# A change to a kernel

A Trainium2 kernel in raw Bass for eight cores. Each change is traced through the code before it is run; then its result is given, and at the end why.

## The inputs

The reference program's inputs, by name, type and shape, before any split over the cores:

~~~text
L0_attn_a_hidden_states: float32 [8, 4096, 1024]
L0_attn_a_Wq: float32 [1024, 1024]
L0_attn_a_Wk: float32 [1024, 1024]
L0_attn_a_Wv: float32 [1024, 1024]
L0_attn_a_Wo: float32 [1024, 1024]
L0_attn_b_maa_x: float32 [1024]
L0_attn_b_maa_w: float32 [1024]
L0_attn_b_maa_k: float32 [1024]
L0_attn_b_maa_v: float32 [1024]
L0_attn_b_maa_r: float32 [1024]
L0_attn_b_maa_g: float32 [1024]
L0_attn_b_maa_w1: float32 [1024, 160]
L0_attn_b_maa_w2: float32 [5, 32, 1024]
L0_attn_b_Wr: float32 [1024, 1024]
L0_attn_b_Wk: float32 [1024, 1024]
L0_attn_b_Wv: float32 [1024, 1024]
L0_attn_b_Wo: float32 [1024, 1024]
L0_attn_b_gate_w1: float32 [1024, 64]
L0_attn_b_gate_w2: float32 [64, 1024]
L0_attn_b_time_decay: float32 [1024]
L0_attn_b_decay_w1: float32 [1024, 64]
L0_attn_b_decay_w2: float32 [64, 1024]
L0_attn_b_u: float32 [16, 64]
L0_attn_b_ln_g: float32 [1024]
L0_attn_b_ln_b: float32 [1024]
L0_ffn_slot_init: float32 [64, 1024]
L0_ffn_w1: float32 [2048, 512]
L0_ffn_b1: float32 [512]
L0_ffn_w2: float32 [512, 64]
L0_ffn_b2: float32 [64]
L0_ffn_tau: float32 [1]
L0_ffn_Wih: float32 [3072, 1024]
L0_ffn_Whh: float32 [3072, 1024]
L0_ffn_bih: float32 [3072]
L0_ffn_bhh: float32 [3072]
L0_ffn_wq: float32 [1024, 256]
L0_ffn_bq: float32 [256]
L0_ffn_wk: float32 [1024, 256]
L0_ffn_bk: float32 [256]
L0_ffn_wv: float32 [1024, 1024]
L0_ffn_bv: float32 [1024]
L0_ffn_ln_g: float32 [1024]
L0_ffn_ln_b: float32 [1024]
L0_ffn_wvp: float32 [1024, 1024]
L0_ffn_bvp: float32 [1024]
L0_ffn_wo: float32 [1024, 1024]
L0_ffn_bo: float32 [1024]
~~~

## The kernel

This version passes the check below. Parts that the changes do not touch are left out, as marked.

~~~python
import contextlib
import itertools
import numpy as np
import ml_dtypes
import concourse.bass as bass
import concourse.mybir as mybir
from concourse.bass_utils import run_bass_kernel_spmd
F32 = mybir.dt.float32
BF16 = mybir.dt.bfloat16
AF = mybir.ActivationFunctionType
ALU = mybir.AluOpType
AX = mybir.AxisListType
BF = ml_dtypes.bfloat16
T, D, NH, HD = 4096, 1024, 16, 64
# ... lines 15 to 25 left out
def prep_host(inputs):
# ... lines 27 to 41 left out
    sh["fbihc"] = _halves(g["L0_ffn_bih"])
# ... lines 43 to 90 left out
    u16 = np.zeros((D, NH), np.float32)
    for h in range(NH):
        u16[h * HD:(h + 1) * HD, h] = u[h]
    sh["bU16"] = np.ascontiguousarray(u16.reshape(NDC, 128, NH))
# ... lines 95 to 116 left out
class Ctx:
# ... lines 118 to 128 left out
    def inc(self, instr, name, k=1):
        instr.then_inc(self.sem[name], k)
        self.c[name] += k
        return self.c[name]
    def wait(self, eng, name, v=None):
# ... lines 134 to 147 left out
        self.on("vector", f)
        return self.c["DV"]
    def gpsync(self):
        def f(gp):
# ... lines 152 to 158 stand in the diff
        tgt = base + 5
        self.c["BAR"] = tgt
        snap = {n: self.c[n] for n in dma_sems}
        dummy = self.dummy
        def body(eng, en):
# ... lines 164 to 170 stand in the diff
            eng.wait_ge(sem, tgt)
        for en in ("tensor", "vector", "scalar", "gpsimd", "sync"):
            self.on(en, lambda eng, en=en: body(eng, en))
class Ev:
    def __init__(self, ctx, name, keys, step=1):
# ... lines 176 to 179 left out
        self.keys = list(keys)
        base = ctx.c[name]
        self.at = {k: base + (i + 1) * step for i, k in enumerate(self.keys)}
        ctx.c[name] = base + len(self.keys) * step
        self.n = 0
    def inc(self, instr, key):
        assert self.keys[self.n] == key, (self.keys[self.n], key)
        self.n += 1
        instr.then_inc(self.sem, self.step)
    def wait_ge(self, eng, key):
        eng.wait_ge(self.sem, self.at[key])
    def closed(self):
        assert self.n == len(self.keys), (self.sem, self.n, len(self.keys))
class Ahead:
    def __init__(self, ctx, stack, slot, half):
        sb = lambda n, shp, dt: ctx.sb("n_" + n, shp, dt, stack=stack)
        self.w2 = sb("w2", (128, 4, 64), BF16)
# ... lines 197 to 209 left out
        self.w1a = w[:, 0:4096].rearrange("p (a o) -> p a o", o=512)
        self.w1b = w[:, 4096:8192].rearrange("p (a o) -> p a o", o=512)
        self.e = {k: Ev(ctx, "n_" + k, range(n), 16)
                  for k, n in (("s", 1), ("w2", 1), ("w1a", 1), ("w1b", 1), ("b", 4))}
        self.x = [Ev(ctx, f"n_x{i}", range(i, 8, 4), 16) for i in range(4)]
        self.v = Ev(ctx, "n_v", ["abs", "tau0", "tau", "stau", "b2"])
class Later:
    def __init__(self, ctx, slot, half):
        self.half = half
        w = slot[:].rearrange("p a b -> p (a b)")
        self.w1a = w[:, 0:4096].rearrange("p (a o) -> p a o", o=512)
        self.e = {"w1a": Ev(ctx, "n_2w1a", [0], 16)}
        self.x = [Ev(ctx, f"n_2x{i}", [4 + i], 16) for i in range(2)]
def build(nc, sh):
    es = contextlib.ExitStack()
    blk = None
    dram = {}
    x0 = nc.dram_tensor("x0", [T, D], F32, kind="ExternalInput").ap()
    for nm, arr in sh.items():
        dt = BF16 if arr.dtype == BF else F32
        dram[nm] = nc.dram_tensor(nm, list(arr.shape), dt, kind="ExternalInput").ap()
    out = nc.dram_tensor("out", [T, D], F32, kind="ExternalOutput").ap()
    x1d = nc.dram_tensor("x1d", [T, D], F32, kind="Internal").ap()
    x2d = nc.dram_tensor("x2d", [T, D], F32, kind="Internal").ap()
# ... lines 234 to 237 left out
    x3d = nc.dram_tensor("x3d", [T, D], F32, kind="Internal").ap()
    blk = es.enter_context(nc.Block())
    ctx = Ctx(nc, blk, es)
    ctx.dummy = None
# ... lines 242 to 245 left out
    xout = sb("xout", (128, BT, 1024), F32)
# ... lines 247 to 258 left out
    def load_consts():
        n = 4 * 16
        ctx.c["LDM"] += n
        def f(sync):
            for dst, src in ((maskA, "maskA"),
# ... lines 264 to 266 left out
                sync.dma_start(out=dst[:], in_=dram[src][:, :]).then_inc(
                    ctx.sem["LDM"], 16)
        return f
    def emit_attn_a(x_in, x_out, nx, consts):
# ... lines 271 to 281 left out
        rs = sb("ars", (128, 4), F32, stack=asc)
# ... lines 283 to 286 left out
        xr = [xout[:, 0, :], xout[:, 1, :]]
# ... lines 288 to 297 left out
        order = {s: i for i, s in enumerate(steps)}
# ... lines 299 to 343 left out
        e_w = {k: [Ev(ctx, f"gld{2 * i + h}", [0], 16) for h in range(2)]
               for i, k in enumerate("qkvo")}
        e_x = [Ev(ctx, f"x{i}", range(i, 32, 4), 16) for i in range(4)]
        e_xr = [Ev(ctx, f"xr{i}", range(i, 32, 2), 16) for i in range(2)]
        e_st = [Ev(ctx, f"st{i}", range(i, 32, 2), 16) for i in range(2)]
# ... lines 349 to 351 left out
        e_rs = Ev(ctx, "pool_LR", range(36))
# ... lines 353 to 497 left out
        def dve(v):
# ... lines 499 to 509 left out
            def norm(g):
                e_rs.wait_ge(v, g)
                e_nm.inc(v.tensor_scalar(htok[:, g % 4, :], xin[:, g % 4, :],
                                         mv[:, g % 4, 0:1], rs[:, g % 4:g % 4 + 1],
                                         ALU.subtract, ALU.mult), g)
            def evict(u):
                ps = psF[uidx[u] % 2]
                kind = u[0]
                if kind == "WO":
                    b, tt, h = u[1], u[2], u[3]
                    g = 4 * b + tt
                    if h == 0:
                        e_xr[g % 2].wait_ge(v, g)
                        if g >= 2:
                            e_st[g % 2].wait_ge(v, g - 2)
# ... lines 525 to 549 left out
                elif kind == "PS":
                    nx.v.inc(v.tensor_copy(staub[:], ps[:, 8:9]), "stau")
                    ins = v.tensor_scalar(nx.smb[:], ps[:, 0:8], 1.0 / 64, None,
                                          ALU.mult)
                elif kind == "PB":
                    nx.v.wait_ge(v, "stau")
                    nx.v.inc(v.tensor_tensor(
                        b2s[:], b2s[:], staub[:, 0:1].broadcast_to([128, 64]),
                        ALU.mult), "b2")
                    ins = v.tensor_tensor(b1p[:], ps[:, 0:4], nx.b1t[:], ALU.add)
                else:
                    ins = v.tensor_tensor(xo[g % 2][:, h * 512:(h + 1) * 512],
                                          ps[:], xr[g % 2][:, h * 512:(h + 1) * 512],
                                          ALU.add)
                e_fe.inc(ins, u)
            def mask(g):
# ... lines 566 to 571 left out
                e_mk.inc(v.tensor_tensor(d, d, mb, ALU.mult), g)
            def onorm(g, par):
# ... lines 574 to 580 left out
                e_on.inc(v.tensor_tensor(
                    Otok[b % 2][:, :, 64 * h:64 * h + 64], o[:, :, 0:64],
                    rz[:, par, :].unsqueeze(2).broadcast_to([128, 4, 64]),
                    ALU.mult), (g, par))
# ... lines 585 to 605 left out
            for s in steps:
                b, p, k = s
                g = 8 * b + p
                if s == (NBLK - 1, 0, 0):
                    nx.e["b"].wait_ge(v, 3)
                    nx.v.inc(v.scalar_tensor_tensor(
                        nx.tau[0:1, 1:2], nx.tau[0:1, 0:1], -1.0,
                        nx.tau[0:1, 0:1], ALU.mult, ALU.max), "abs")
# ... lines 614 to 636 left out
        def pool(gp):
# ... lines 638 to 641 left out
            def weight(g):
                for k, w, src, h in wts.get(g, []):
                    cs = slice(h * 512, (h + 1) * 512)
                    e_w[k][h].inc(gp.dma_start(
                        out=w[:, :, cs],
                        in_=dram[src][:, cs].rearrange("(dc p) o -> p dc o", p=128)),
# ... lines 648 to 652 left out
            for i, piece, g in work:
# ... lines 654 to 661 left out
                if g == 8:
                    nx.e["s"].inc(gp.dma_start(out=S0b[0:64, :], in_=dram["fslot"][:, :]), 0)
                    nx.e["w2"].inc(gp.dma_start(
                        out=nx.w2[:], in_=dram["fw2"].rearrange("(oc p) s -> p oc s", p=128)),
                        0)
                if g == 32:
                    e_fill.wait_ge(gp, ("Q", NBLK - 1, 7))
                    for key, dst in (("w1b", nx.w1b), ("w1a", nx.w1a)):
                        nx.e[key].inc(gp.dma_start(
                            out=dst, in_=dram["f" + key].rearrange(
                                "(dc p) o -> p dc o", p=128)), 0)
                e_mv.wait_ge(gp, g)
                e_ve.inc(gp.tensor_scalar(ve[:, g % 4:g % 4 + 1],
                                          mv[:, g % 4, 1:2], 1e-5, None, ALU.add), g)
                e_ve.wait_ge(gp, g)
# ... lines 677 to 682 stand in the diff
            def ldx(g):
                if g >= 4:
                    e_nm.wait_ge(s_, g - 4)
                if g < 32:
                    e_x[g % 4].inc(s_.dma_start(
                        out=xin[:, g % 4, :], in_=x_in[g * 128:(g + 1) * 128, :]), g)
                else:
                    nx.x[g % 4].inc(s_.dma_start(
                        out=xin[:, g % 4, :],
                        in_=x_out[(g - 32) * 128:(g - 31) * 128, :]), g - 32)
            def ldr(g):
                if g >= 2:
                    e_fe.wait_ge(s_, ("WO", (g - 2) // 4, (g - 2) % 4, 1))
                e_xr[g % 2].inc(s_.dma_start(out=xr[g % 2],
                                             in_=x_in[g * 128:(g + 1) * 128, :]), g)
            def st(g):
                e_fe.wait_ge(s_, ("WO", g // 4, g % 4, 1))
                e_st[g % 2].inc(s_.dma_start(out=x_out[g * 128:(g + 1) * 128, :],
# ... lines 701 to 708 left out
            consts(s_)
# ... lines 710 to 713 left out
            for i, (dst, src) in enumerate(((nx.b1t[:], dram["fb1"][:, :]),
# ... lines 715 to 717 left out
                nx.e["b"].inc(s_.dma_start(out=dst, in_=src), i)
# ... lines 719 to 726 left out
            for u in tail:
                if u[0] == "WO" and u[3] == 1:
                    g = 4 * u[1] + u[2]
# ... lines 730 to 737 stand in the diff
        blk.gpsimd(pool)
        blk.sync(sp)
        for e in ([e_bn, e_mv, e_ve, e_rs, e_nm, e_fill, e_fe, e_sc, e_ex, e_mk,
                   e_pv, e_rc, e_on] + e_x + e_xr + e_st
# ... lines 742 to 748 stand in the diff
        hfe = [hfeat, fsb("hf1", (128, NDC, BLK), BF16)]
        htok2 = fsb("htok2", (128, BT, 1024), BF16)
        xo2 = xout[:, 0:2, :].rearrange("p a b -> p (a b)").bitcast(BF16)
# ... lines 752 to 754 left out
        hts = ht4 + hts + xo4 if first else \
# ... lines 756 to 766 left out
        w2 = nx.w2 if first else fsb("w2", (128, 4, 64), BF16)
        Wx = [fsb(f"Wx{i}", (128, NDC, 1024), BF16) for i in range(3)]
        sT = nx.sT if first else fsb("sT", (128, 8, 64), BF16)
# ... lines 770 to 772 left out
        rs = fsb("rs", (128, 2), F32)
# ... lines 774 to 785 left out
        if first:
            bhb = xout[0:1, 2:4, :].rearrange("p a b -> p (a b)").bitcast(BF16)
            hst = [aT[:, 3072 - i * 1024:4096 - i * 1024].bitcast(F32)
# ... lines 789 to 798 left out
        w1a = w0[:, 0:4096].rearrange("p (a o) -> p a o", o=512)
# ... lines 800 to 815 left out
        def around(b):
# ... lines 817 to 819 left out
            return [
                ("GM", b, 0), ("LS", n[1]), ("LR", n[1]), ("TA", b - 1),
# ... lines 822 to 824 left out
                ("GM", b, 2), ("LS", n[2]), ("LR", n[2]), ("TB", b - 1),
                ("LT", n[1]),
                ("GM", b, 3), ("LS", n[3]), ("LN", n[2]), ("LR", n[3]),
                ("LN", n[3]),
                ("LT", n[2]), ("LS", m0), ("LR", m0),
# ... lines 830 to 834 left out
        order = []
        for b in range(-2, NBLK + 1):
            for t in around(b):
                lim = 32 if t[0] in ("LS", "LR", "LN", "LT", "SI") else NBLK
                if t[0] == "H" and not (first and 3 <= b <= 5):
                    continue
                if t[0] in ("LS", "LR", "LN") and t[1] < 4:
# ... lines 842 to 849 left out
        g_lr = ev("pool_LR", of("LR"))
        e_ve = ev("ve", of("LR") + ["mid"])
        e_bn = ev("bn", of("LS"))
        e_lg = ev("lg", of("TA"))
# ... lines 854 to 857 left out
        e_x = [ev(f"x{i}", range(i + (8 if first or i < 2 else 4), 32, 4), 16) for i in range(4)]
        if not first:
# ... lines 860 to 874 left out
            e_st = ev("st0", range(32), 16)
        wparts = {"1": 0 if first else 1, "qk": 2, "v": 1, "vp": 1, "o": 1}
        e_w = {k: ev(f"gld{i}", range(n), 16)
               for i, (k, n) in enumerate(wparts.items())}
# ... lines 879 to 881 left out
        if first:
# ... lines 883 to 885 left out
            e_hl = [ev(f"xr{i}", [i], 16) for i in range(2)]
# ... lines 887 to 895 left out
        mg = ev("mid_g", ["rs"])
# ... lines 897 to 900 left out
        if not first:
# ... lines 902 to 904 left out
        def pe(t):
            def tr(ps, src, n):
                for dc in range(NDC):
                    mm = t.transpose(ps[:, dc * n:(dc + 1) * n],
                                     src[:, dc * 128:(dc + 1) * 128],
                                     identb[0:n, 0:n])
                return mm
            for tok in order:
# ... lines 913 to 940 left out
                elif k == "GM":
                    b, oc = tok[1], tok[2]
                    i = gidx[tok]
                    if i >= 2:
                        u = fF[i - 2]
                        if u[0] == "H":
                            d_["H"].wait_ge(t, u)
# ... lines 948 to 959 stand in the diff
                                      hfe[b % 2][:, dc, :],
                                      start=(dc == 0), stop=(dc == NDC - 1))
                    p_["GM"].inc(mm, tok)
# ... lines 963 to 968 stand in the diff
                        for oc in range(4):
                            mm = t.matmul(psL[:, tt * 64:(tt + 1) * 64],
                                          Gf[:, oc, tt * 128:(tt + 1) * 128],
                                          w2[:, oc, :], start=(oc == 0),
# ... lines 973 to 1012 left out
            def tr4(ps, src):
                for c in range(4):
                    mm = t.transpose(ps[:, c * 128:(c + 1) * 128],
                                     src[:, c * 128:(c + 1) * 128], identb[:])
# ... lines 1017 to 1030 left out
            for i, key in ((0, "gr"), (2, "gn"), (1, "gz")):
                e_wih[i].wait_ge(t, 0)
                if key == "gz":
                    mvv.wait_ge(t, "gr")
                mp.inc(rows64(psF[i % 2] if i < 2 else psC[:, 512:1024], slots,
                              Wih[i]), key)
# ... lines 1037 to 1040 left out
            for j, key in ((0, "q"), (1, "k")):
# ... lines 1042 to 1047 left out
                mp.inc(mm, key)
# ... lines 1049 to 1083 left out
            if first:
# ... lines 1085 to 1096 left out
        def act(a):
# ... lines 1098 to 1136 left out
            if first:
                return
            for g in range(32):
                p2v.wait_ge(a, (g, 1))
                e_st.inc(a.dma_start(out=x_out[g * 128:(g + 1) * 128, :],
                                     in_=xs[g]), g)
        def dve(v):
            def vt(ins, key):
                mvv.inc(ins, key)
                mvv.wait_ge(v, key)
            for tok in order:
                k = tok[0]
                if k == "LS":
                    g = tok[1]
                    if g < (8 if first else 6):
# ... lines 1152 to 1159 left out
                elif k == "LN":
# ... lines 1161 to 1163 left out
                    g_lr.wait_ge(v, ("LR", g))
                    d_["LN"].inc(v.tensor_scalar(
                        hts[g % 12], xt[g % 4], mv[:, g % 2, 0:1],
                        rs[:, g % 2:g % 2 + 1], ALU.subtract, ALU.mult), tok)
                elif k == "TA":
# ... lines 1169 to 1172 left out
                    e_lg.inc(v.scalar_tensor_tensor(
                        lgt[:], psL[:, 0:256].rearrange("p (a s) -> p a s", s=64),
                        staub[:, 0:1], b2s[:].unsqueeze(1).broadcast_to([128, 4, 64]),
                        ALU.mult, ALU.add), tok)
                    e_lg.wait_ge(v, tok)
# ... lines 1178 to 1188 left out
                elif k == "TB":
# ... lines 1190 to 1192 left out
                    for tt in range(BT):
                        ins = v.scalar_tensor_tensor(
                            lgt[:, tt, :], mr[:, tt, :], -1.0e38, ex[:, tt, :],
                            ALU.is_lt, ALU.mult, accum_out=sm[:, tt:tt + 1])
# ... lines 1197 to 1200 left out
                    d_["TB"].inc(v.tensor_tensor(
                        alpha[:, 4 * b:4 * b + 4, :], lgt[:],
                        rc[:].unsqueeze(2).broadcast_to([128, 4, 64]), ALU.mult),
                        tok)
                elif k == "AT":
                    b = tok[1]
                    if first and b in (4, 6):
# ... lines 1208 to 1211 left out
                elif k == "H":
# ... lines 1213 to 1215 left out
                    if j < 2:
                        e_hl[j].wait_ge(v, j)
                        ins = v.tensor_tensor(hst[j], ps[:], hst[j], ALU.add)
                    else:
                        e_hs[0].wait_ge(v, 0)
                        ins = v.tensor_copy(hst[0], ps[:])
# ... lines 1222 to 1229 left out
            vt(v.tensor_scalar(sib, psC[:, 0:512], sst[:, 1:2], None, ALU.mult), "si")
# ... lines 1231 to 1239 left out
            vt(v.tensor_tensor(T1, Cr, Hn, ALU.mult), "rn")
# ... lines 1241 to 1247 left out
            vt(v.tensor_tensor(T2, Cz, T2, ALU.mult), "z*")
# ... lines 1249 to 1254 left out
            for j, key in ((0, "q"), (1, "k")):
                mp.wait_ge(v, key)
                mvv.inc(v.tensor_tensor(
# ... lines 1258 to 1260 left out
                    ALU.add), key)
# ... lines 1262 to 1265 left out
            vt(v.tensor_scalar(sst[0:64, 3:4], sst[0:64, 2:3], -0.0625, None,
                               ALU.mult), "nmax")
            ma.wait_ge(v, "exp")
            vt(v.reciprocal(sst[0:64, 5:6], sst[0:64, 4:5]), "arec")
            vt(v.tensor_scalar(at[:], ae[:].unsqueeze(1).broadcast_to([64, 2, 64]),
                               sst[0:64, 5:6], None, ALU.mult), "atb")
# ... lines 1272 to 1277 left out
            vt(v.scalar_tensor_tensor(sst[:, 7:8], sst[:, 6:7], sst[:, 6:7],
                                      sst[:, 7:8], ALU.mult, ALU.add), "ms")
            mp.wait_ge(v, "ms")
            vt(v.tensor_scalar(sst[:, 8:10], psE[:, 0:2], 0.5, None, ALU.mult), "mean")
            vt(v.scalar_tensor_tensor(sst[:, 10:11], sst[:, 8:9], sst[:, 8:9],
                                      sst[:, 9:10], ALU.mult, ALU.subtract), "nvar")
            mg.wait_ge(v, "rs")
            vt(v.tensor_scalar(T2, T1, sst[:, 8:9], rs[:, 0:1],
                               ALU.subtract, ALU.mult), "n")
            e_w["ln"].wait_ge(v, 1)
            vt(v.tensor_tensor(T1, T2, lng, ALU.mult), "g")
# ... lines 1289 to 1301 left out
            if first:
# ... lines 1303 to 1312 left out
        def pool(gp):
            gp.memset(mhalf[:], -0.5)
            def rows(src):
                return src.rearrange("(dc p) o -> p dc o", p=128)
            if not first:
                e_w["1"].inc(gp.dma_start(
                    out=w2[:],
                    in_=dram["fw2"].rearrange("(oc p) s -> p oc s", p=128)), 0)
            else:
                e_0["bh"].inc(gp.dma_start(out=bhb[:, 0:3072], in_=dram["fbhh"][:, :]), 0)
                for i in range(3):
                    e_whh[i].inc(gp.dma_start(
                        out=Wih[i][:],
                        in_=rows(dram["fWhhT"][:, i * 1024:(i + 1) * 1024])), 0)
            calls = [(e_w["v"], 0, wv_[:], nx.half["fwv"][:, :]),
                     (e_w["vp"], 0, wvp_[:], nx.half["fwvp"][:, :]),
                     (e_w["o"], 0, wo_[:], nx.half["fwo"][:, :])]
            if not first:
# ... lines 1331 to 1336 left out
            for tok in order:
                if tok[0] == "LR":
# ... lines 1339 to 1344 left out
                    g_lr.inc(gp.tensor_tensor(rs[:, g % 2:g % 2 + 1],
                                              ve[:, g % 2:g % 2 + 1], mhalf[:],
                                              ALU.pow), tok)
                    for e, n, dst, src in itertools.islice(calls, 1):
                        e.inc(gp.dma_start(out=dst, in_=rows(src)), n)
# ... lines 1350 to 1355 left out
            if first:
                for j, key, last in ((1, "k", "gr"), (2, "r", "gz"), (3, "o", "gz")):
                    mp.wait_ge(gp, last)
                    bw_pre[key].inc(gp.dma_start(
                        out=W[j][:], in_=rows(dram["bW" + key])), 0)
            mvv.wait_ge(gp, "nvar")
            e_ve.inc(gp.tensor_scalar(ve[:, 0:1], sst[:, 10:11], -1.0, 1e-5,
# ... lines 1363 to 1375 stand in the diff
            e_w["b"].inc(s_.dma_start(out=bq[:, 2:4], in_=dram["fbk"][:, :]), 1)
            e_w["b"].inc(s_.dma_start(out=bvp[:], in_=dram["fbvp"][:, :]), 2)
            def ldy(gs):
                for g in gs:
                    e_y[grp[g]].inc(s_.dma_start(
                        out=xs[g], in_=x_in[g * 128:(g + 1) * 128, :]), g)
            for tok in order:
                if tok[0] == "LN" and tok[1] + 4 < 32:
                    ldx(tok[1] + 4)
                    if not first and tok[1] == 27:
# ... lines 1386 to 1396 stand in the diff
            if first:
                e_hs[0].wait_ge(s_, 2)
                e_hs[1].wait_ge(s_, 1)
            p_["GM"].wait_ge(s_, ("GM", NBLK - 2, 3))
            if not first:
                p_["SI"].wait_ge(s_, ("SI", 23))
                ldy(groups[1])
            for i, (dst, src) in enumerate(((Cr, ghd[:, 0:512]),
                                            (Cz, ghd[:, 512:1024]),
                                            (Cn, dram["fbihc"][:, 1024:1536]),
                                            (Hn, ghd[:, 1024:1536]))):
                e_w["ca"].inc(s_.dma_start(out=dst, in_=src), i)
            p_["GM"].wait_ge(s_, ("GM", NBLK - 1, 3))
            for i, (dst, src) in enumerate(((S0f[0:64, :], dram["fslot"][:, 0:512]),
# ... lines 1411 to 1413 left out
                e_w["bc"].inc(s_.dma_start(out=dst, in_=src), i)
            for i, (dst, src) in enumerate(((lng, "flngc"), (lnb, "flnbc"))):
                e_w["ln"].inc(s_.dma_start(out=dst, in_=dram[src][:, :]), i)
            if not first:
# ... lines 1418 to 1421 left out
            if first:
                for g in range(2):
                    bw_pre["x"][g].inc(s_.dma_start(
                        out=xt[g], in_=x_in[g * 128:(g + 1) * 128, :]), g)
# ... lines 1426 to 1428 left out
            for key, n in (("gr", 5), ("gn", 6), ("gz", 7), ("k", 8), ("v", 9),
                           ("sv1", 10)):
                mp.wait_ge(s_, key)
                ldy(groups[n])
            e_st.wait_ge(s_, 31)
# ... lines 1434 to 1439 left out
    def emit_attn_b(x_in, x_mid, x_out, bw_pre, nx):
# ... lines 1441 to 1450 left out
        gw2, dw2 = gd2[0:64, :], gd2[64:128, :]
        gwo = bsb("gwo", (64, 1024), BF16)
        dw1 = bsb("dw1", (128, 8, 64), BF16)
        u16 = bsb("u16", (128, 8, 16), BF16)
# ... lines 1455 to 1477 left out
        S = bsb("S", (128, 8, 64), F32)
# ... lines 1479 to 1485 left out
        rs = bsb("rs", (128, 2), F32)
# ... lines 1487 to 1496 left out
        xr = [xin[:, 2, :], xin[:, 3, :]]
        ysq = xout[:, 0, :]
# ... lines 1499 to 1501 left out
        yg = htok[:, 2, :]
# ... lines 1503 to 1510 left out
        def around(n, eng):
            c = 2 * n
            return {
# ... lines 1514 to 1565 left out
                "pool": [
                    ("MX", n, 2, 0), ("MX", n, 2, 1), ("RS", c), ("SA", c + 1),
                    ("MX", n + 1, 0, 0), ("DV", c + 1), ("MX", n + 1, 0, 1),
                    ("MX", n + 1, 0, 2), ("MX", n + 1, 0, 3), ("RS", c + 1),
                    ("MX", n + 1, 1, 0), ("MX", n + 1, 1, 1), ("LR", c + 5),
                    ("MX", n + 1, 1, 2), ("MX", n + 1, 1, 3), ("AL", n + 1),
                    ("RK", c + 2), ("XX", n + 2), ("LR", c + 6), ("SA", c + 2),
# ... lines 1573 to 1579 left out
        by_tile = {"LT", "LS", "LR", "LN", "WO", "ST", "P2", "S2"}
        by_chunk = {"W", "Y", "SQ", "E", "SA", "SU", "SB", "RD", "RS", "YN", "G",
# ... lines 1582 to 1588 left out
        pool_k = ("LR", "XX", "MX", "AL", "RK", "DV", "SA", "RS")
        kinds_of = {"pe": pe_k, "act": act_k, "dve": dve_k, "pool": pool_k,
                    "sp": ("S2", "LN", "ST")}
        def listed(eng):
            order = []
            for n in range(-5, NB2 + 5):
                for t in around(n, eng):
                    lim = 32 if t[0] in by_tile or t[0] in by_chunk else NB2
                    if t[0] in ("LS", "LR", "LN"):
# ... lines 1598 to 1602 left out
        order = {e: listed(e) for e in kinds_of}
# ... lines 1604 to 1623 left out
        def mix_done(eng, n, pr):
            ts = [t for t in of("pool", "MX") if t[1:3] == (n, pr) and not hyb(t)]
            if ts:
                g_["MX"].wait_ge(eng, ts[-1])
# ... lines 1628 to 1642 left out
        def mm_free(eng, tok):
            i = mxi[tok]
            if i >= 2:
                u = mxs[i - 2]
                (d_ma if hyb(u) else g_["MX"]).wait_ge(eng, u)
# ... lines 1648 to 1653 left out
        g_ = {k: Ev(ctx, "pool_" + k, [t for t in of("pool", k)
# ... lines 1655 to 1657 left out
        e_rs = Ev(ctx, "b_rs", of("pool", "LR"))
# ... lines 1659 to 1662 left out
        e_st = [Ev(ctx, f"st{i}", range(i, 32, 2), 16) for i in range(2)]
        e_s2 = [Ev(ctx, f"s2_{i}", range(i, 32, 2), 16) for i in range(2)]
        wparts = {"mw1": 1, "mw2": 3, "dw": 2, "gw": 1, "u": 1}
        e_w = {k: Ev(ctx, f"gld{i}", range(n), 16)
               for i, (k, n) in enumerate(wparts.items())}
# ... lines 1668 to 1673 left out
        e_g2m = Ev(ctx, "b_g2m", ["mul"])
        e_g2v = Ev(ctx, "b_g2v", ["ev", "cp0", "cp1"])
        e_g2p = Ev(ctx, "b_g2p", ["tp", "mm0", "mm1"])
        e_lg = Ev(ctx, "wld3", range(3), 16)
# ... lines 1678 to 1706 left out
        def add_mix(eng, tok):
            n, pr, s = tok[1], tok[2], tok[3]
            mm = mm_[mxi[tok] % 2]
            if pr < 2:
                dst = mixb[:, 0:2, 2 * s:2 * s + 2, :] if pr == 0 else \
# ... lines 1712 to 1721 left out
        def pe(t):
            for tok in order["pe"]:
# ... lines 1724 to 1839 left out
                elif k == "D":
# ... lines 1841 to 1843 left out
                    g_["RK"].wait_ge(t, ("RK", tok[1]))
# ... lines 1845 to 1875 left out
                elif k == "Y":
# ... lines 1877 to 1881 left out
                    g_["DV"].wait_ge(t, ("DV", q))
# ... lines 1883 to 1930 left out
                if tok == GATE:
                    e_g2m.wait_ge(t, "mul")
# ... lines 1933 to 1948 left out
        def act(a):
            e_w["sm"].wait_ge(a, 1)
            for tok in order["act"]:
# ... lines 1952 to 1956 left out
                if k == "LT":
                    n, c = tok[1] // 2, tok[1] % 2
                    if c == 0 and n >= 1:
                        g_["XX"].wait_ge(a, ("XX", n - 1))
# ... lines 1961 to 1965 left out
                    src = bank(tok)[:].bitcast(BF16).rearrange(
                        "p (a q) -> p a q", q=128)
                    if c == 1:
                        a.activation(hfx[(n + 1) % 2][:, :, 0:1],
                                     src[:, :, 127:128], AF.Identity)
                    ins = a.activation(hf[n % 2][:, :, c * 128:(c + 1) * 128],
                                       src, AF.Identity)
                elif k == "XA":
                    n = tok[1]
                    g_["XX"].wait_ge(a, ("XX", n))
# ... lines 1976 to 1988 left out
                elif k == "LN":
# ... lines 1990 to 1995 left out
                    g_["LR"].wait_ge(a, ("LR", g))
                    dst, x = (htk[g % 2], xi[g % 2]) if g < 32 else \
                        (ha[g - 32], xa[g - 32])
                    ins = a.activation(dst, x, AF.Identity,
                                       bias=nm[:, g % 2:g % 2 + 1],
                                       scale=rs[:, g % 2:g % 2 + 1])
# ... lines 2002 to 2033 left out
                elif k in ("K", "R"):
                    n, o2 = tok[1], tok[2]
                    dst = kf if k == "K" else rf
                    if o2 == 0 and n > 0:
                        d_["MU"].wait_ge(a, ("MU", 2 * n - 1))
                        g_["RK"].wait_ge(a, ("RK", 2 * n - 1))
                        a_["RB"].wait_ge(a, ("RB", 2 * n - 1))
                    p_[k].wait_ge(a, tok)
                    ins = a.activation(
                        dst[:, 2 * o2:2 * o2 + 2, :],
# ... lines 2044 to 2057 left out
                elif k == "EX":
# ... lines 2059 to 2064 left out
                    if part == 0:
                        g_["AL"].wait_ge(a, ("AL", q // 2))
# ... lines 2067 to 2071 left out
                    else:
                        o0 = 4 * (part - 2)
                        if part == 3:
                            if q >= 2:
                                g_["SA"].wait_ge(a, ("SA", q - 2))
# ... lines 2077 to 2092 left out
                elif k == "SQ":
# ... lines 2094 to 2097 left out
                    ins = a.activation(ysq, psY[:].rearrange("p a b -> p (a b)"),
# ... lines 2099 to 2107 left out
        def dve(v):
            ysv = ysq.rearrange("p (a b j) -> p a b j", a=2, j=64)
            def centre(dc):
                x = xr[dc % 2]
# ... lines 2112 to 2117 left out
                e_cv.inc(v.scalar_tensor_tensor(
                    Wv[:, dc, :].rearrange("p (h j) -> p h j", j=64),
                    gn[:].unsqueeze(2).broadcast_to([128, 16, 64]), -1.0 / 64,
                    x3, ALU.mult, ALU.add), dc)
            for tok in order["dve"]:
# ... lines 2123 to 2126 left out
                if tok == ("XXX", 0):
# ... lines 2128 to 2133 left out
                    v.memset(cib[:, 0:1], 0.0)
                    m3 = m01[:].rearrange("p (a t) -> p a t", t=128)
                    v.memset(m3[:, :, 1:128], 1.0)
                    v.memset(m3[:, :, 0:1], 0.0)
# ... lines 2138 to 2143 stand in the diff
                    g, h = tok[1], tok[2]
                    if h == 0:
                        e_x[g % 2].wait_ge(v, g)
                    p_["P2"].wait_ge(v, tok)
# ... lines 2148 to 2167 left out
                elif k == "MX":
                    n, pr, s = tok[1], tok[2], tok[3]
                    mm = mm_[mxi[tok] % 2]
                    if hyb(tok):
                        a_["MX"].wait_ge(v, tok)
                        src = mm[:]
                    else:
                        mm_free(v, tok)
                        p_["MX"].wait_ge(v, tok)
                        src = pbank(tok)[:].rearrange("p a q -> p (a q)")
                    if pr < 2:
                        m4 = mm[:].rearrange("p (a q) -> p a q", a=2)
                        ins = v.tensor_tensor(
                            m4, src.rearrange("p (a q) -> p a q", a=2),
                            xx[:, 2 * s:2 * s + 2, :].rearrange(
                                "p a q -> p (a q)").unsqueeze(1).broadcast_to(
                                [128, 2, 512]), ALU.mult)
                    else:
                        ins = v.tensor_tensor(
                            mm[:], src, xx[:, 4 * s:4 * s + 4, :].rearrange(
                                "p a q -> p (a q)"), ALU.mult)
# ... lines 2189 to 2195 left out
                elif k == "PW":
# ... lines 2197 to 2200 left out
                    ins = v.tensor_tensor_scan(
                        cib[:, 1 + o2 * 512:1 + (o2 + 1) * 512], m01[:],
                        bank(tok)[:], 0.0, ALU.mult, ALU.add)
                elif k == "MU":
# ... lines 2205 to 2214 left out
                    v.tensor_tensor(khf[:], ksl, res[2][:], ALU.mult)
                    v.scalar_tensor_tensor(kbase[:, :, c, :], res[1][:],
                                           3.73324200e32, ksl, ALU.min, ALU.mult)
                    ins = v.tensor_tensor(rbase[:, :, c, 1:128], rsl[:, :, 1:128],
                                          res[0][:, :, 1:128], ALU.mult)
                elif k == "D":
                    q = tok[1]
                    if q >= 2:
                        g_["DV"].wait_ge(v, ("DV", q - 2))
                    p_["D"].wait_ge(v, tok)
                    ins = v.tensor_copy(dsb[:, q % 2, :], bank(tok)[:, 0:16])
                elif k == "W":
                    q, hh = tok[1], tok[2]
                    if hyb(tok):
                        a_["W"].wait_ge(v, tok)
                        src = Pb[:, hh, :, :, :]
                    else:
# ... lines 2232 to 2234 left out
                        src = pbank(tok)[:].rearrange("p a (j t) -> p a j t", t=128)
                    ins = v.tensor_tensor(
                        Pb[:, hh, :, :, :], src,
                        maskB[:, :].unsqueeze(1).unsqueeze(1).broadcast_to(
                            [128, 2, 4, 128]), ALU.mult)
                elif k == "SU":
                    q = tok[1]
                    g_["SA"].wait_ge(v, ("SA", q))
# ... lines 2243 to 2246 left out
                elif k == "RD":
                    q = tok[1]
                    if q > 0:
                        g_["RS"].wait_ge(v, ("RS", q - 1))
                    a_["SQ"].wait_ge(v, ("SQ", q))
                    ins = v.reduce_sum(gn[:].unsqueeze(2),
                                       ysq.rearrange("p (h j) -> p h j", j=64), AX.X)
                elif k == "YN":
                    q = tok[1]
                    g_["RS"].wait_ge(v, ("RS", q))
                    ins = v.tensor_tensor(
                        ysq.rearrange("p (h j) -> p h j", j=64),
                        psY[:].rearrange("p a (h j) -> p (a h) j", j=64),
                        rstd[:].unsqueeze(2).broadcast_to([128, 16, 64]), ALU.mult)
                elif k == "G":
# ... lines 2262 to 2267 left out
                    ins = v.tensor_tensor(
                        yg.rearrange("p (a b j) -> p a b j", b=2, j=64)[:, :, par, :],
                        ysv[:, par, :, :],
                        bank(tok)[:].rearrange("p (a j) -> p a j", j=64), ALU.mult)
                else:
# ... lines 2273 to 2276 left out
                    x = xr[q % 2][:, h * 512:(h + 1) * 512]
                    ins = v.tensor_tensor(x, bank(tok)[:], x, ALU.add)
                d_[k].inc(ins, tok)
                if tok == GATE:
# ... lines 2281 to 2284 left out
                    for h in range(2):
                        e_g2p.wait_ge(v, f"mm{h}")
                        e_g2v.inc(v.tensor_copy(gwo[:, h * 512:(h + 1) * 512],
# ... lines 2288 to 2294 stand in the diff
                    ("mw2", mw2[0][:], dram["bmw2a"][:, :]),
# ... lines 2296 to 2307 stand in the diff
                        out=nx.w1a, in_=dram["fw1a"].rearrange(
                            "(dc p) o -> p dc o", p=128)), 0)
                if k == "LR":
# ... lines 2311 to 2318 left out
                    e_rs.inc(gp.tensor_tensor(rs[:, g % 2:g % 2 + 1],
                                              ve[:, g % 2:g % 2 + 1],
                                              mhalf[:, 0:1], ALU.pow), tok)
                    e_rs.wait_ge(gp, tok)
                    ins = gp.tensor_scalar(nm[:, g % 2:g % 2 + 1],
                                           mv[:, g % 2, 0:1],
                                           rs[:, g % 2:g % 2 + 1], -1.0,
                                           ALU.mult, ALU.mult)
# ... lines 2327 to 2337 stand in the diff
                    a_["LT"].wait_ge(gp, ("LT", 2 * n + 1))
                    h = hfx[n % 2]
                    ins = gp.tensor_tensor(xx[:], h[:, :, 0:BL], h[:, :, 1:BL + 1],
# ... lines 2341 to 2349 left out
                elif k == "AL":
# ... lines 2351 to 2354 left out
                    last = cib[:, 1:8 * BL + 1].rearrange(
                        "p (a b t) -> p a b t", b=2, t=128)[:, :, :, 127]
                    ins = gp.tensor_scalar(ALb[:], last, -1.0, None, ALU.mult)
                elif k == "RK":
# ... lines 2359 to 2364 left out
                    ins = gp.tensor_tensor(rk[:], rf[:, :, c * 128:(c + 1) * 128],
                                           kf[:, :, c * 128:(c + 1) * 128], ALU.mult)
                elif k == "DV":
# ... lines 2368 to 2375 left out
                    ins = gp.tensor_tensor(
# ... lines 2377 to 2379 left out
                        dsb[:, c, :].rearrange("p (a b) -> p b a", b=2).unsqueeze(
                            3).broadcast_to([128, 2, 8, 64]), ALU.mult)
                elif k == "SA":
# ... lines 2383 to 2386 left out
                    ins = gp.tensor_tensor(
                        S[:], S[:], alx[:, :, q % 2:q % 2 + 1].broadcast_to(
                            [128, 8, 64]), ALU.mult)
                else:
                    d_["RD"].wait_ge(gp, ("RD", tok[1]))
                    e_gv.inc(gp.tensor_scalar(gv[:], gn[:], 6.4e-4, None,
                                              ALU.add), tok)
                    e_gv.wait_ge(gp, tok)
                    ins = gp.tensor_tensor(
# ... lines 2396 to 2401 stand in the diff
                    p_["V"].wait_ge(s_, ("V", NB2 - 1, 1, 1))
                    p_["GW"].wait_ge(s_, ("GW", NB2 - 1))
                    p_["R"].wait_ge(s_, ("R", NB2 - 1, 3))
# ... lines 2405 to 2407 left out
                if g >= 32:
                    e_x[g % 2].inc(s_.dma_start(
                        out=xa[g - 32], in_=x_out[(g - 32) * 128:(g - 31) * 128, :]), g)
                    return
                e_x[g % 2].inc(s_.dma_start(out=xi[g % 2],
                                            in_=x_in[g * 128:(g + 1) * 128, :]), g)
# ... lines 2414 to 2417 left out
            def ldr(g):
                if g >= 2:
                    e_st[g % 2].wait_ge(s_, g - 2)
                e_s2[g % 2].wait_ge(s_, g)
                e_xr[g % 2].inc(s_.dma_start(out=xr[g % 2],
# ... lines 2423 to 2425 left out
            e_lg.inc(s_.dma_start(out=ysq[0:64, :], in_=dram["bgw2"][:, :]), 0)
            e_lg.inc(s_.dma_start(out=xr[0][0:64, :], in_=dram["blng"][:, :]), 1)
            e_lg.inc(s_.dma_start(out=xr[1][0:64, :], in_=dram["blnb"][:, :]), 2)
# ... lines 2429 to 2432 left out
            e_g2m.wait_ge(s_, "mul")
            for dc in range(8):
                if dc >= 2:
                    e_cv.wait_ge(s_, dc - 2)
                e_wv[dc % 2].inc(s_.dma_start(
                    out=xr[dc % 2], in_=dram["bWv"][dc * 128:(dc + 1) * 128, :]), dc)
# ... lines 2439 to 2441 left out
            for tok in order["sp"]:
# ... lines 2443 to 2446 left out
                elif tok[0] == "ST":
                    g = tok[1]
                    d_["WO"].wait_ge(s_, ("WO", g, 1))
                    e_st[g % 2].inc(s_.dma_start(
                        out=x_out[g * 128:(g + 1) * 128, :], in_=xr[g % 2]), g)
                    if g + 2 < 32:
                        ldr(g + 2)
                    if g == 28:
                        ldx(34)
                        ldx(35)
                        for i in range(2):
                            a_["LN"].wait_ge(s_, ("LN", 32 + i))
# ... lines 2459 to 2487 stand in the diff
    sh, xs = prep_host(inputs)
    nc = bass.Bass("TRN2", target_bir_lowering=False)
    nc, ctx = build(nc, sh)
    in_maps = [dict(sh, x0=xs[i]) for i in range(8)]
# ... lines 2492 to 2494 left out
~~~

## The check

Each version is built for the chip and then run in the instruction-level simulator with its race detector on. The run must end, and the outputs must be finite and agree with the reference within bounds. A version can fail by a data race, a semaphore race, a deadlock, NaN or inf, wrong values, a read of memory that it has not written, or a refusal by the build. The simulator fills memory that was never written with NaN and refuses most reads of bytes that still belong to an earlier tile.

## Change 1, to the kernel above

~~~diff
--- before.py
+++ after.py
@@ -152,7 +152,7 @@
             self.inc(gp.engine_nop(), "GP")
         self.on("gpsimd", f)
         return self.c["GP"]
-    def barrier(self):
+    def barrier(self, last=False):
         sem = self.sem["BAR"]
         dma_sems = ["LDM"]
         base = self.c["BAR"]
@@ -164,7 +164,7 @@
             for n in dma_sems:
                 if snap[n]:
                     eng.wait_ge(self.sem[n], snap[n])
-            if en == "sync":
+            if en == "sync" or en == "gpsimd" and not last:
                 eng.sem_inc(sem, 1)
             else:
                 eng.drain().then_inc(sem, 1)
@@ -677,6 +677,7 @@
                 e_rs.inc(gp.tensor_tensor(rs[:, g % 4:g % 4 + 1],
                                           ve[:, g % 4:g % 4 + 1], mhalf[:],
                                           ALU.pow), g)
+            e_rs.wait_ge(gp, 35)
             for nm in nx.half:
                 nx.h[nm].wait_ge(gp, nx.h[nm].keys[-1])
         def sp(s_):
@@ -730,8 +731,6 @@
                     st(g)
                     if g + 2 < 32:
                         ldr(g + 2)
-            for i in range(2):
-                e_st[i].wait_ge(s_, 30 + i)
         blk.tensor(pe)
         blk.scalar(act)
         blk.vector(dve)
@@ -742,7 +741,8 @@
                   + [e for es_ in e_w.values() for e in es_]):
             e.closed()
         asc.close()
-    def emit_ffn(x_in, x_out, tag, first, bw_pre=None, nx=None):
+        return e_st
+    def emit_ffn(x_in, x_out, tag, first, stored, bw_pre=None, nx=None):
         fsc = contextlib.ExitStack()
         fsb = lambda n, shp, dt: ctx.sb(tag + n, shp, dt, stack=fsc)
         ev = lambda n, keys, step=1: Ev(ctx, n, keys, step)
@@ -948,12 +948,8 @@
                         else:
                             a_["GM"].wait_ge(t, u)
                     if oc == 0:
-                        if b == 0 and first:
+                        if b == 0:
                             nx.e["w1a"].wait_ge(t, 0)
-                            nx.e["w2"].wait_ge(t, 0)
-                        elif b == 0:
-                            nx.e["w1a"].wait_ge(t, 0)
-                            e_w["1"].wait_ge(t, 0)
                         a_["LT"].wait_ge(t, ("LT", 4 * b + 3))
                     for dc in range(NDC):
                         mm = t.matmul(psF[i % 2][:], w1a[:, dc, oc * 128:(oc + 1) * 128],
@@ -963,6 +959,8 @@
                 elif k == "LM":
                     b = tok[1]
                     a_["GM"].wait_ge(t, ("GM", b, 3))
+                    if b == 0:
+                        (nx.e["w2"] if first else e_w["1"]).wait_ge(t, 0)
                     if b > 0:
                         d_["TA"].wait_ge(t, ("TA", b - 1))
                     for tt in range(BT):
@@ -1363,13 +1361,20 @@
                                       ALU.mult, ALU.add), "mid")
             e_ve.wait_ge(gp, "mid")
             mg.inc(gp.tensor_tensor(rs[:, 0:1], ve[:, 0:1], mhalf[:], ALU.pow), "rs")
+            mg.wait_ge(gp, "rs")
         def sp(s_):
             def ldx(g):
                 if g >= 8:
                     d_["LN"].wait_ge(s_, ("LN", g - 4))
+                if g >= 30:
+                    stored[g % 2].wait_ge(s_, g)
                 e_x[g % 4].inc(s_.dma_start(out=xt[g % 4],
                                             in_=x_in[g * 128:(g + 1) * 128, :]), g)
-            if not first:
+            if first:
+                for i in range(2):
+                    e_hl[i].inc(s_.dma_start(
+                        out=hst[i], in_=dram["fbihc"][:, i * 512:(i + 1) * 512]), i)
+            else:
                 for g in (6, 7):
                     ldx(g)
             e_w["b"].inc(s_.dma_start(out=bq[:, 0:2], in_=dram["fbq"][:, :]), 0)
@@ -1386,11 +1391,6 @@
                         ldy(groups[0])
                 elif tok[0] == "H":
                     j = hs_i[tok]
-                    if j == 0:
-                        for i in range(2):
-                            e_hl[i].inc(s_.dma_start(
-                                out=hst[i],
-                                in_=dram["fbihc"][:, i * 512:(i + 1) * 512]), i)
                     d_["H"].wait_ge(s_, tok)
                     e_hs[j % 2].inc(s_.dma_start(
                         out=ghd[:, j * 512:(j + 1) * 512], in_=hst[j % 2]), j)
@@ -2138,6 +2138,10 @@
                     e_ini.inc(v.engine_nop(), "dve")
                     e_ini.wait_ge(v, "dve")
                     e_w["sm"].wait_ge(v, 1)
+                    e_lg.wait_ge(v, 2)
+                    v.tensor_tensor(gw2, ysq[0:64, :], xr[0][0:64, :], ALU.mult)
+                    e_g2m.inc(v.tensor_tensor(yg[0:64, :], ysq[0:64, :],
+                                              xr[1][0:64, :], ALU.mult), "mul")
                 if k not in dve_k:
                     continue
                 if k == "P2":
@@ -2288,7 +2292,7 @@
                                                psY[0:64, 1, :]), f"cp{h}")
         def pool(gp):
             gp.memset(mhalf[:], -0.5)
-            for key, dst, src in (
+            consts = [
                     ("mw1", mw1[:], dram["bmw1"].rearrange("(dc p) o -> p dc o", p=128)),
                     ("dw", dw1[:], dram["bdw1"].rearrange("(dc p) o -> p dc o", p=128)),
                     ("dw", dw2, dram["bdw2"][:, :]),
@@ -2296,12 +2300,18 @@
                     ("mw2", mw2[1][:], dram["bmw2b"][:, :]),
                     ("mw2", mw2[2][:], dram["bmw2c"][:, :]),
                     ("gw", gw1[:], dram["bgw1"].rearrange("(dc p) o -> p dc o", p=128)),
-                    ("u", u16[:], dram["bU16"].rearrange("a p h -> p a h"))):
-                e_w[key].inc(gp.dma_start(out=dst, in_=src), e_w[key].keys[e_w[key].n])
+                    ("u", u16[:], dram["bU16"].rearrange("a p h -> p a h"))]
+            def load(some):
+                for key, dst, src in some:
+                    e_w[key].inc(gp.dma_start(out=dst, in_=src),
+                                 e_w[key].keys[e_w[key].n])
+            load(consts[:1])
             for tok in order["pool"]:
                 k = tok[0]
                 if k not in pool_k:
                     continue
+                if tok == ("XX", 0):
+                    load(consts[1:])
                 if tok == ("RS", 30):
                     p_["V"].wait_ge(gp, ("V", NB2 - 1, 1, 1))
                     nx.e["w1a"].inc(gp.dma_start(
@@ -2327,11 +2337,6 @@
                 elif k == "XX":
                     n = tok[1]
                     if n == 0:
-                        e_lg.wait_ge(gp, 2)
-                        gp.tensor_tensor(gw2, ysq[0:64, :], xr[0][0:64, :],
-                                         ALU.mult)
-                        e_g2m.inc(gp.tensor_tensor(yg[0:64, :], ysq[0:64, :],
-                                                   xr[1][0:64, :], ALU.mult), "mul")
                         e_ini.wait_ge(gp, "dve")
                     else:
                         d_["MX"].wait_ge(gp, ("MX", n - 1, 2, 1))
@@ -2396,6 +2401,8 @@
                         rstd[:], gv[:], mhalf[:, 0:1].broadcast_to([128, 16]),
                         ALU.pow)
                 g_[k].inc(ins, tok)
+            g_["RS"].wait_ge(gp, ("RS", 31))
+            g_["LR"].wait_ge(gp, ("LR", 35))
         def sp(s_):
             def ldx(g):
                 if g >= 34:
@@ -2459,29 +2466,28 @@
                             nx.x[i].inc(s_.dma_start(
                                 out=xi[i],
                                 in_=x_out[(4 + i) * 128:(5 + i) * 128, :]), 4 + i)
-            for i in range(2):
-                e_st[i].wait_ge(s_, 30 + i)
         blk.tensor(pe)
         blk.scalar(act)
         blk.vector(dve)
         blk.gpsimd(pool)
         blk.sync(sp)
         bsc.close()
+        return e_st
     consts = load_consts()
     nsc = contextlib.ExitStack()
     nx = Ahead(ctx, nsc, W[0], half)
-    emit_attn_a(x0, x1d, nx, consts)
+    stored = emit_attn_a(x0, x1d, nx, consts)
     ctx.barrier()
     bw_pre = {k: Ev(ctx, "bw" + k, range(1), 16) for k in "kro"}
     bw_pre["x"] = [Ev(ctx, f"b_x{i}", range(i, 36, 2), 16) for i in range(2)]
-    emit_ffn(x1d, None, "f1_", True, bw_pre, nx)
+    emit_ffn(x1d, None, "f1_", True, stored, bw_pre, nx)
     nsc.close()
     ctx.barrier()
     nx2 = Later(ctx, W[0], half)
-    emit_attn_b(x1d, x2d, x3d, bw_pre, nx2)
+    stored = emit_attn_b(x1d, x2d, x3d, bw_pre, nx2)
     ctx.barrier()
-    emit_ffn(x3d, out, "f2_", False, None, nx2)
-    ctx.barrier()
+    emit_ffn(x3d, out, "f2_", False, stored, None, nx2)
+    ctx.barrier(last=True)
     es.close()
     return nc, ctx
 def kernel(**inputs):
~~~

### Trace

1. The diff, hunk by hunk.
- `barrier`: gains `last`. Sync already used a bare `sem_inc`; gpsimd now does too, unless `last`.
- `emit_attn_a` pool: adds `e_rs.wait_ge(gp, 35)`.
- `emit_attn_a` sp: removes the `e_st[i]` waits for 30 and 31 (semaphores `st0`, `st1`), and returns `e_st`.
- `emit_ffn`: takes `stored`. `GM` loses its w2 wait; `LM` at b == 0 gains it.
- `emit_ffn` pool: adds `mg.wait_ge(gp, "rs")`.
- `emit_ffn` sp: `ldx` for g >= 30 waits on `stored[g % 2]`; the two `fbihc` loads into `hst[0]`, `hst[1]` (semaphores `xr0`, `xr1`) move to the start.
- `emit_attn_b` dve: takes over the two multiplies into `gw2` and `yg`, with the `e_lg` wait; they leave pool.
- `emit_attn_b` pool: the constant list is split, one load first and the rest at `("XX", 0)`; waits on `RS` 31 and `LR` 35 are added at the end.
- `emit_attn_b` sp: removes the same two store waits and returns `e_st`.
- Calls: pass `stored`; the final barrier has `last=True`.

2. Gpsimd without a drain. In attn_a the last printed pool compute is the `rs` power for g = 35, now waited on. The `ve` result is waited on at each g by `e_ve.wait_ge(gp, g)`. In attn_b the ends of `RS` and `LR` are waited on explicitly. The other kinds have readers on draining engines: `SA` by `SU`, `DV` by `Y`, `RK` by `D`, `AL` by `EX`, `XX` by `XA`, and `MX` through `mix_done`. In ffn, `mg` is waited on for "rs". No unfinished pool compute is visible at a barrier.

3. The w2 move. `GM` multiplies `w1a` by `hfe`; only `LM` has `w2[:, oc, :]`. With first, `nx.e["w2"]` is waited on before the first `LM`; otherwise `e_w["1"]`, which has one key. `wparts["1"]` is 0 with first, and the conditional picks the other event. Closed.

4. The moved multiplies. The operands are `ysq[0:64, :]`, `xr[0][0:64, :]`, `xr[1][0:64, :]`: all SBUF, all starting at partition 0, so the differing-quadrant hazard does not arise. `e_lg.wait_ge(v, 2)` waits for all three loads. `e_g2m` has the single key "mul", still incremented once. Sync waits on "mul" before reloading `xr` from `bWv`, as before. Could DVE starve? The three `e_lg` loads are issued ahead of sync's wait on "mul". No printed cycle.

5. Split constants. `e_w[key].keys[e_w[key].n]` yields the keys in sequence for either list: `mw1` 1, `dw` 2, `mw2` 3, `gw` 1, `u` 1, all covered. `load(consts[1:])` precedes the `e_ini` wait in the `XX` 0 branch. The full token lists are partly left out, but no printed consumer sits ahead of `XX` 0.

6. Early `hst` loads. `hst[0]` is `aT[:, 3072:4096]` and `hst[1]` is `aT[:, 2048:3072]`. `AT` treats b = 4 and 6 specially, which agrees with columns 2048 and 3072, and `H` still precedes those by its own waits. Whether these bytes have an earlier owner depends on left-out lines; that is not decided here.

7. DRAM reads after the unfinished stores. Stores 30 and 31 go to rows 3840 to 4095 of x1d or x3d. `ldx(30)` waits on `st0` at key 30 and `ldx(31)` on `st1` at key 31. Earlier rows were waited on: in attn_a, DVE waits on `e_st` g - 2 up to 29; in attn_b, `ldr(g)` waits on g - 2 up to 29. So the destination side is covered in both phases.

8. The source side of those stores. Question: who overwrites the SBUF bytes that stores 30 and 31 read? In attn_b the store is `out=x_out[...], in_=xr[g % 2]`, with `xr = [xin[:, 2, :], xin[:, 3, :]]`. So store 30 reads `xin[:, 2, :]` and store 31 reads `xin[:, 3, :]`. After `ST` 31 sync has no store wait left; the barrier gives `eng.sem_inc(sem, 1)` for sync, and its only DMA waits are on `LDM`. Other engines' drains do not wait for sync's DMAs.

9. The next phase. In the second ffn, sp starts with `for g in (6, 7): ldx(g)`. At g = 6 neither `g >= 8` nor `g >= 30` holds, so the load into `xt[2]` is issued with no wait; likewise g = 7 into `xt[3]`. The definition of `xt` is left out, but the preloads tie it down: attn_a loads rows 0 to 7 into `xin[:, g % 4, :]` under `nx.x`, to be consumed as the first ffn's `xt[g % 4]`; attn_b preloads rows 4 and 5 into `xi[0]`, `xi[1]`, while `e_x` for i = 2, 3 starts at 6, 7. Thus `xt[2]` and `xt[3]` are by this evidence `xin[:, 2, :]` and `xin[:, 3, :]`, the very store sources.

10. Does the shared sync queue order store 30 before load 6? The Trainium skill on DMA says that two DMAs through one engine are not ordered, and that the completion semaphore is the ordering an author has. It does say that a later descriptor's completion implies the earlier one has finished reading, on the same ring, but that is no promise before the later write begins to land. The first wait on `st0` key 30 comes only at `ldx(30)`, long after. The pair read `xin[:, 2, :]` by store 30 and write by load 6 is unordered; store 31 and load 7 are the same.

11. The same question in the first ffn. attn_a writes `xo[g % 2]` and stores from it; `xr` holds `xout` slots 0 and 1. The definition of `xo` is left out; slots 2 and 3 of `xout` would be the natural place. The first ffn's pool issues `e_0["bh"]` into `bhb`, which is `xout[0:1, 2:4, :]`, right after the barrier, on the gpsimd queue. If `xo` is there, stores 30 and 31 race with that load too, across queues. This depends on an unseen line.

12. Semaphore reuse. The second ffn's `e_st` uses `st0` again, from the Activation queue. Its stores follow `P2`, and the normalising of rows 30 and 31 follows sync's `stored` waits at keys 30 and 31. Old increments land before new ones. Closed.

13. Weighing. The removed store waits protected two things: the DRAM rows, and the SBUF source tiles. The new `stored` waits restore only the first. The reuse of `xin` slots 2 and 3 by loads 6 and 7 is the best-supported fault, with `bhb` over `xout` slots 2 and 3 a possible earlier one. Both are write-after-read hazards of DMAs that nothing orders. Doubt remains from the hidden definitions and from whether the detector treats same-queue DMAs as ordered. The forecast is a data race.

Verdict before the run: it fails with a data race (chance of passing: 23 in 100).

### Result

The version failed with a data race.

~~~text
RaceCondition: Single-core race (core 0)
WRITE(xout) without proper synchronization with prior op READ(xout) that updates st0 to 256, but this WRITE only waited on st0 >= 240. Both are SDMA packets (numbered per (queue, engine) ring, over the whole run, in the order their producers registered them): prior is packets on HWDGE queue of SP (qSPDynamicHW) engines 0,1,2,3,4,5,6,7,8,9,10,11,12,13,14,15 (#111 on engine 0); current is packets on SWDGE queue 0 (qPoolDynamic) engines 0,1,2,3,4,5,6,7,8,9,10,11,12,13,14,15 (#60 on engine 0): different DMA queues, and nothing but a waited semaphore orders packets across queues. Remedy: wait the e [cut]
Prior Instruction I-8603 :  SP DMACopy out=[dt.float32@x1d_set+3932160:[[1024, 128], [1, 1024]]] in=[dt.float32@xout_set+2048:[[4096, 128], [1, 1024]]] queue=qSPDynamicHW mode=Copy oob_is_err=True cce_op=AluOpType.bypass single_packet=False ant_dge_precooked=True  update:S[st0]+=16
Current Instruction I-10587 :  PL DMACopy out=[dt.bfloat16@xout_set+4096:[[8192, 1], [192, 16], [1, 192]]] in=[dt.float32@fbhh_set:[[192, 16], [1, 1], [1, 192]]] queue=qPoolDynamic mode=Copy oob_is_err=True cce_op=AluOpType.bypass single_packet=False ant_dge_precooked=False  update:S[gld8]+=16
~~~

## Trying a fix

Step 11 found it: store 30 reads `xout_set+2048`, slot 2, and raises `st0` to 256; Pool's `bhb` load writes there having waited for 240. Pool needs `stored` keys 30 and 31 first. Steps 8 to 10 give the twin: loads 6 and 7 need the same keys on sync.

~~~diff
--- before.py
+++ after.py
@@ -1318,4 +1318,6 @@
                     in_=dram["fw2"].rearrange("(oc p) s -> p oc s", p=128)), 0)
             else:
+                for i in range(2):
+                    stored[i].wait_ge(gp, 30 + i)
                 e_0["bh"].inc(gp.dma_start(out=bhb[:, 0:3072], in_=dram["fbhh"][:, :]), 0)
                 for i in range(3):
@@ -1377,4 +1379,5 @@
             else:
                 for g in (6, 7):
+                    stored[g % 2].wait_ge(s_, g + 24)
                     ldx(g)
             e_w["b"].inc(s_.dma_start(out=bq[:, 0:2], in_=dram["fbq"][:, :]), 0)
~~~

Both pairs now have the full completion count of stores 30 and 31 before the overwrite. The stores were issued before sync joined the barrier, so the waits cannot close a cycle, and they add no increments. The barriers stay without store waits. A left-out writer of `xout` slots 2 and 3, or a race from the early `hst` loads or the moved multiplies, could still show; a pass is more likely. Chance of passing: 75 in 100.

The patched version passed the check.

The run confirms that Pool's two waits before the `bhb` load cure the reported race; the patched version was not run on a chip. The message asks only for the wait on store 30; the wait on store 31 rests on the left-out `xo`, since `bhb[:, 0:3072]` also covers the first half of `xout` slot 3. The two waits give up the overlap of that load, and of the Pool work behind it, with the two stores. "Loads 6 and 7 need the same keys" is not shown: it rests on the left-out `xt`, and those waits, which no run tested alone, may be more order than needed.

## Why change 1 failed

The deciding rule is in the message and on the Trainium skill's DMA page: across queues only a waited completion semaphore orders DMAs. Before the change, sync's closing `e_st[i].wait_ge(s_, 30 + i)` in `emit_attn_a` stood ahead of the barrier and held every engine for both stores. A chip could be harmed too: if the load lands first, `x1d` receives `fbhh` bytes. No chip run is shown (not run).

The trace in hindsight. The forecast before the run was right. Step 11 names the reported pair, though it rested on the left-out definition of `xo`; the message settles that for store 30.

One clause of step 9 is false: of rows 0 to 7 only rows 4 to 7 are left for the first ffn's `xt`. `ldx(36)` to `ldx(39)` wait on `e_nm` at 32 to 35 and load over rows 0 to 3, which `emit_attn_a` has by then normalised. Rows 4 to 7 give the step the same evidence.

Step 13 ranked the `xin` pair of steps 8 to 10 above the reported one. That pair rests on the left-out `xt`, and the message does not show it. Step 10 is also wrong that one ring gives no promise: within one queue of one DMA engine, a later packet's write comes after an earlier packet's read. Step 13 repeats the mistake where it counts this pair among DMAs "that nothing orders". Nothing is ordered across engines, so the pair is a race only where a store's read and the load's write of the same bytes fall on different engines. Both DMAs are on sync's queue and have the same shape, so they likely share their rings. No run tested this. The patched version waits for keys 30 and 31 before `ldx(6)` and `ldx(7)` in any case.

The doubt in step 6 about an earlier owner of `hst` was not what failed first, and the patched version passed with those early loads in place.

To carry over. When a wait for a final store is moved past a barrier, list every later writer of the store's source bytes as well as every reader of its DRAM rows. Check that each one is ordered behind the store's full semaphore count; a writer on the same ring as the store's read is ordered after that read without it.
